# A change to a kernel

A Trainium2 kernel in raw Bass. Each change is traced through the code before it is run; then its result is given, and at the end why.

## The inputs

From the reference program:

~~~python
kernel_name = 'mk_dlrm_tower_d1_rec_r8_325c94'
~~~

The reference program's inputs, by name, type and shape:

~~~text
dense_ctx: float32 [2048, 16]
ids: int32 [2048, 40]
tbl_0: float32 [12500, 64]
tbl_1: float32 [1250, 64]
tbl_2: float32 [1250, 64]
tbl_3: float32 [125000, 64]
tbl_4: float32 [1250, 64]
tbl_5: float32 [12500, 64]
tbl_6: float32 [125000, 64]
tbl_7: float32 [1000, 64]
tbl_8: float32 [1000, 64]
tbl_9: float32 [125000, 64]
tbl_10: float32 [12500, 64]
tbl_11: float32 [1250, 64]
tbl_12: float32 [12500, 64]
tbl_13: float32 [1250, 64]
tbl_14: float32 [1000, 64]
tbl_15: float32 [1250, 64]
tbl_16: float32 [1250, 64]
tbl_17: float32 [1250, 64]
tbl_18: float32 [1250, 64]
tbl_19: float32 [1250, 64]
tbl_20: float32 [1000, 64]
tbl_21: float32 [1000, 64]
tbl_22: float32 [1250, 64]
tbl_23: float32 [1000, 64]
tbl_24: float32 [1250, 64]
tbl_25: float32 [12500, 64]
tbl_26: float32 [12500, 64]
tbl_27: float32 [1250, 64]
tbl_28: float32 [1250, 64]
tbl_29: float32 [12500, 64]
tbl_30: float32 [1250, 64]
tbl_31: float32 [1000, 64]
tbl_32: float32 [1000, 64]
tbl_33: float32 [1000, 64]
tbl_34: float32 [1000, 64]
tbl_35: float32 [1250, 64]
tbl_36: float32 [1250, 64]
tbl_37: float32 [1000, 64]
tbl_38: float32 [1000, 64]
tbl_39: float32 [1250, 64]
W_top1: float32 [796, 512]
b_top1: float32 [512]
W_top2: float32 [512, 256]
b_top2: float32 [256]
W_top3: float32 [256, 1]
L0_rec_W: float32 [780, 64, 64]
~~~

## The kernel

This version passes the check below.

~~~python
import concourse.bass as bass
import concourse.mybir as mybir
import numpy as np
from contextlib import ExitStack
B, F, D, DENSE = 2048, 40, 64, 16
N1, N2 = 512, 256
P128 = 128
GROUPS = 4
GB = B // GROUPS
TILES = GB // P128
PAIRS = F // 2
def unit_list():
    out = []
    for k in reversed(range(PAIRS)):
        out += [(k, jp) for jp in range(PAIRS - 1, k, -1)]
        if k % 2 == 0:
            out.append((k, k))
    return out
UNITS = unit_list()
NU = len(UNITS)
QUADS = NU // 2
ZT = 7
FIRST_QUADS = QUADS - 32 * (ZT // 2)
DENSE_ROW = 16
W_COLS = 2 * D
W_UNITS, W_SLOTS = 10, 3
W_LOADS = NU // W_UNITS
START = {}
for _n, (_k, _jp) in enumerate(UNITS):
    START.setdefault(_k, _n)
START[PAIRS - 1] = 0
def z_part(q):
    return (0, q) if q < FIRST_QUADS else (1 + (q - FIRST_QUADS) // 32, (q - FIRST_QUADS) % 32)
def part_end(p):
    return FIRST_QUADS + 32 * p
def z_place(block, half):
    part, at = z_part(block // 4)
    if part == 0:
        return 32 * (block % 4) + 2 * at + half, 0
    return 32 * (block % 4) + at, 2 * part - 1 + half
def unit_pairs(n):
    k, jp = UNITS[n]
    if k == jp:
        return [(0, 1, 2 * k, 2 * k + 1, False), (1, 0, 2 * k + 2, 2 * k + 3, True)]
    return [(b, h, 2 * k + b, 2 * jp + h, False) for b in range(2) for h in range(2)]
def z_slot(g, t):
    return ZT if t == 0 and g % 2 else t
U_SLOTS, P_SLOTS, STAGE_SLOTS = 3, 12, 6
BATCH = 4
PACE = 6.4
RAMP_UNITS, UNITS_PER_PAIR, PAIR_LEAD = 112, 10, 18
MLP_STEPS = N1 // P128 + N2 // P128 + 1
TOTAL = GROUPS * NU
def tr_at(m):
    g, r = divmod(m, PAIRS)
    if g == 0:
        first = START[PAIRS - 1 - r]
        return first - 0.5 + 0.01 * r if r < 9 else min(first - 4.5, PACE * m - 16)
    return RAMP_UNITS + UNITS_PER_PAIR * (m - PAIRS) + PAIR_LEAD + 0.3
def gather_after(m, i):
    if m < PAIRS:
        return 0
    return RAMP_UNITS + UNITS_PER_PAIR * (m - PAIRS) + i * UNITS_PER_PAIR // (2 * TILES)
def red_at(q):
    batch = 2 * q // BATCH
    return min((batch + 2) * BATCH - 0.5 + 0.0001 * (q % BATCH), TOTAL - 0.4 + 0.0001 * q)
def mlp_at(g, m):
    at = red_at((g + 1) * QUADS - 1)
    if g == GROUPS - 1:
        return at + 0.01 * (m + 1)
    return at + (m + 1) * BATCH + 0.1 + (BATCH if m >= 4 else 0) + (BATCH if m == 6 else 0)
def pe_order():
    steps = [(tr_at(m), ("tr", *divmod(m, PAIRS))) for m in range(GROUPS * PAIRS)]
    steps += [(n, ("main", *divmod(n, NU))) for n in range(TOTAL)]
    steps += [(red_at(q), ("red", *divmod(q, QUADS))) for q in range(GROUPS * QUADS)]
    steps += [(mlp_at(g, m), ("mlp", g, m)) for g in range(GROUPS) for m in range(MLP_STEPS)]
    return [s for _, s in sorted(steps, key=lambda x: x[0])]
PE_STEPS = pe_order()
U_USES = [s for s in PE_STEPS if s[0] != "red"]
U_AT = {s: k for k, s in enumerate(U_USES)}
ZP = 1 + ZT // 2
def act_order():
    steps = [(tr_at(m) + 0.001, ("v", *divmod(m, PAIRS))) for m in range(GROUPS * PAIRS)]
    steps += [(red_at(g * QUADS + part_end(p) - 1) + 0.001, ("z", g, p)) for g in range(GROUPS) for p in range(ZP)]
    steps += [(mlp_at(g, m) + 0.001, ("mlp", g, m)) for g in range(GROUPS) for m in range(MLP_STEPS)]
    return [s for _, s in sorted(steps, key=lambda x: x[0])]
def build(nc, ids, tables, dense_t, w_units, w1, b1, w2, b2, w3, y):
    fp32, i32 = mybir.dt.float32, mybir.dt.int32
    ALU = mybir.AluOpType
    ACT = mybir.ActivationFunctionType
    ctx = ExitStack()
    with ctx:
        def sb(name, shape, dt=fp32):
            return ctx.enter_context(nc.sbuf_tensor(name, shape, dt))
        def sem(name):
            return ctx.enter_context(nc.semaphore(name))
        V = sb("V", [P128, 2, PAIRS, GB])
        wf = sb("wf", [P128, W_SLOTS, W_UNITS * W_COLS])
        P = sb("P", [P128, P_SLOTS, 2, GB])
        z = sb("z", [P128, ZT + 1, GB])
        w1s = sb("w1s", [P128, ZT, N1])
        w2s = sb("w2s", [P128, N1 // P128, N2])
        w3s = sb("w3s", [P128, N2 // P128])
        b1s = sb("b1s", [P128, N1 // P128])
        b2s = sb("b2s", [P128, N2 // P128])
        h1 = sb("h1", [P128, N1 // P128, GB])
        h2 = sb("h2", [P128, N2 // P128, GB])
        ys = sb("ys", [P128, GB])
        stage = sb("stage", [P128, STAGE_SLOTS, TILES, P128])
        idx = sb("idx", [P128, GROUPS * TILES, F], i32)
        ident = sb("ident", [P128, P128])
        sel = sb("sel", [P128, 62])
        half = sb("half", [P128, 63])
        Ups = ctx.enter_context(nc.psum_tensor("Ups", [P128, U_SLOTS, 2, GB], fp32))
        Zps = ctx.enter_context(nc.psum_tensor("Zps", [P128, 2, GB], fp32))
        idx_loaded = sem("idx_loaded")
        consts_loaded = sem("consts_loaded")
        ident_zeroed = sem("ident_zeroed")
        ident_ready = sem("ident_ready")
        sel_zeroed = sem("sel_zeroed")
        sel_ready = sem("sel_ready")
        gathered = [sem(f"gathered{n}") for n in range(STAGE_SLOTS)]
        wf_loaded = [sem(f"wf_loaded{n}") for n in range(W_SLOTS)]
        dense_loaded = sem("dense_loaded")
        tr_done = sem("tr_done")
        main_done = sem("main_done")
        red_done = sem("red_done")
        mlp_done = sem("mlp_done")
        mul_done = sem("mul_done")
        v_done = sem("v_done")
        z_done = sem("z_done")
        mlp_out = sem("mlp_out")
        y_written = sem("y_written")
        block = ctx.enter_context(nc.Block())
        def wait(eng, s, value):
            if value > 0:
                eng.wait_ge(s, value)
        @block.sync
        def _(sp):
            sp.dma_start(idx[:, :, :], ids).then_inc(idx_loaded, 16)
            for c in range(GROUPS * W_LOADS):
                if c == W_SLOTS:
                    for dst, src in (
                        (w1s[:, :, :], w1),
                        (w2s[:, :, :], w2.rearrange("(k p) n -> p k n", p=P128)),
                        (w3s[:, :], w3),
                        (b1s[:, :], b1),
                        (b2s[:, :], b2),
                    ):
                        sp.dma_start(dst, src).then_inc(consts_loaded, 16)
                wait(sp, main_done, (c - W_SLOTS + 1) * W_UNITS)
                x = c % W_LOADS
                sp.dma_start(wf[:, c % W_SLOTS, :], w_units[:, x * W_UNITS * W_COLS:(x + 1) * W_UNITS * W_COLS]
                             ).then_inc(wf_loaded[c % W_SLOTS], 16)
            sp.wait_ge(y_written, 16 * GROUPS)
        @block.gpsimd
        def _(pool):
            pool.memset(ident[:, :], 0.0).then_inc(ident_zeroed, 1)
            pool.wait_ge(ident_zeroed, 1)
            pool.affine_select(out=ident[:, :], in_=ident[:, :], compare_op=ALU.not_equal, fill=1.0, base=0,
                               pattern=[[-1, P128]], channel_multiplier=1).then_inc(ident_ready, 1)
            pool.wait_ge(idx_loaded, 16)
            for m in range(GROUPS * PAIRS):
                g, r = divmod(m, PAIRS)
                wait(pool, tr_done, m - STAGE_SLOTS + 1)
                for t in range(TILES):
                    for f in range(2):
                        wait(pool, mul_done, gather_after(m, 2 * t + f))
                        field = 2 * (PAIRS - 1 - r) + f
                        pool.indirect_dma_start(
                            out=stage[:, m % STAGE_SLOTS, t, D * f:D * f + D], out_offset=None, in_=tables[field][:, :],
                            in_offset=bass.IndirectOffsetOnAxis(ap=idx[:, g * TILES + t, field:field + 1], axis=0),
                        ).then_inc(gathered[m % STAGE_SLOTS], 16)
        @block.scalar
        def _(act):
            for kind, g, x in act_order():
                if kind == "v":
                    m = g * PAIRS + x
                    slot = U_AT[("tr", g, x)] % U_SLOTS
                    act.wait_ge(tr_done, m + 1)
                    wait(act, mul_done, (g - 1) * NU)
                    act.copy(V[:, g % 2, PAIRS - 1 - x, :], Ups[:, slot, 0, :]).then_inc(v_done, 1)
                elif kind == "z":
                    act.wait_ge(red_done, g * QUADS + part_end(x))
                    if g and x:
                        act.wait_ge(mlp_done, (g - 1) * MLP_STEPS + 4)
                    if g > 1 and not x:
                        act.wait_ge(mlp_done, (g - 2) * MLP_STEPS + 4)
                    if x:
                        act.copy(z[:, 2 * x - 1:2 * x + 1, :], Zps[:, :, :]).then_inc(z_done, 1)
                    else:
                        act.copy(z[:, z_slot(g, 0), :], Zps[:, 0, :]).then_inc(z_done, 1)
                        act.wait_ge(z_done, g * ZP + 1)
                        act.dma_start(z[DENSE_ROW:DENSE_ROW + DENSE, z_slot(g, 0), :],
                                      dense_t[:, g * GB:(g + 1) * GB]).then_inc(dense_loaded, 16)
                else:
                    slot = U_AT[("mlp", g, x)] % U_SLOTS
                    if g == 0 and x == 0:
                        act.wait_ge(consts_loaded, 16 * 5)
                    act.wait_ge(mlp_done, g * MLP_STEPS + x + 1)
                    if x < 4:
                        act.activation(h1[:, x, :], Ups[:, slot, 0, :], ACT.Relu, bias=b1s[:, x:x + 1]
                                       ).then_inc(mlp_out, 1)
                    elif x < 6:
                        act.activation(h2[:, x - 4, :], Ups[:, slot, 0, :], ACT.Relu, bias=b2s[:, x - 4:x - 3]
                                       ).then_inc(mlp_out, 1)
                    else:
                        wait(act, y_written, 16 * g)
                        act.copy(ys[0:1, :], Ups[0:1, slot, 0, :]).then_inc(mlp_out, 1)
                        act.wait_ge(mlp_out, (g + 1) * MLP_STEPS)
                        act.dma_start(y[g * GB:(g + 1) * GB, :].rearrange("n o -> o n"), ys[0:1, :]
                                      ).then_inc(y_written, 16)
        @block.vector
        def _(dve):
            dve.memset(sel[:, :], 0.0).then_inc(sel_zeroed, 1)
            dve.wait_ge(sel_zeroed, 1)
            dve.memset(sel[0:D, 30:31], 1.0).then_inc(sel_ready, 1)
            dve.memset(sel[D:P128, 31:32], 1.0).then_inc(sel_ready, 1)
            dve.memset(half[:, :], 0.0).then_inc(sel_zeroed, 1)
            dve.wait_ge(sel_zeroed, 2)
            dve.memset(half[:, 31:32], 1.0).then_inc(sel_ready, 1)
            for n in range(TOTAL):
                g, x = divmod(n, NU)
                k, jp = UNITS[x]
                slot = U_AT[("main", g, x)] % U_SLOTS
                if k == jp:
                    v = V[:, g % 2, k:k + 2, :]
                else:
                    v = V[:, g % 2, jp:jp + 1, :].to_broadcast([P128, 2, GB])
                dve.wait_ge(main_done, n + 1)
                wait(dve, red_done, (n - P_SLOTS) // 2 + 1)
                dve.tensor_tensor(P[:, n % P_SLOTS, :, :], Ups[:, slot, :, :], v, ALU.mult).then_inc(mul_done, 1)
        @block.tensor
        def _(pe):
            pe.wait_ge(ident_ready, 1)
            pe.wait_ge(sel_ready, 3)
            def wait_slot(step):
                k = U_AT[step] - U_SLOTS
                if k < 0:
                    return
                kind, g, x = U_USES[k]
                if kind == "main":
                    pe.wait_ge(mul_done, g * NU + x + 1)
                elif kind == "tr":
                    pe.wait_ge(v_done, g * PAIRS + x + 1)
                else:
                    pe.wait_ge(mlp_out, g * MLP_STEPS + x + 1)
            for step in PE_STEPS:
                kind, g, x = step
                if kind != "red":
                    wait_slot(step)
                    slot = U_AT[step] % U_SLOTS
                if kind == "tr":
                    m = g * PAIRS + x
                    pe.wait_ge(gathered[m % STAGE_SLOTS], 16 * 2 * TILES * (m // STAGE_SLOTS + 1))
                    for t in range(TILES):
                        last = pe.transpose(Ups[:, slot, 0, P128 * t:P128 * (t + 1)], stage[:, m % STAGE_SLOTS, t, :],
                                            ident[:, :])
                    last.then_inc(tr_done, 1)
                elif kind == "main":
                    n = g * NU + x
                    k, jp = UNITS[x]
                    c, u = divmod(n, W_UNITS)
                    if u == 0:
                        pe.wait_ge(wf_loaded[c % W_SLOTS], 16 * (c // W_SLOTS + 1))
                    pe.wait_ge(v_done, g * PAIRS + PAIRS - k)
                    for strip in range(4):
                        for b in range(2):
                            rows, out = slice(D * b, D * b + D), slice(32 * strip, 32 * strip + 32)
                            pair = k + 1 if b and k == jp else k
                            at = u * W_COLS + 32 * strip
                            last = pe.matmul(Ups[out, slot, b, :], wf[rows, c % W_SLOTS, at:at + 32],
                                             V[rows, g % 2, pair, :], start=True, stop=True)
                    last.then_inc(main_done, 1)
                elif kind == "red":
                    part, at = z_part(x)
                    pe.wait_ge(mul_done, g * NU + 2 * x + 2)
                    if at == 0:
                        wait(pe, z_done, g * ZP + part)
                    for strip in range(4):
                        n = g * NU + 2 * x + strip // 2
                        out = slice(32 * strip, 32 * strip + 32)
                        start, stop = at == 0, x + 1 == part_end(part)
                        if part == 0:
                            last = pe.matmul(Zps[out, 0, :], sel[:, 30 - 2 * at:62 - 2 * at],
                                             P[:, n % P_SLOTS, strip % 2, :], start=start, stop=stop)
                            continue
                        for h in range(2):
                            rows = slice(D * h, D * h + D)
                            last = pe.matmul(Zps[out, h, :], half[rows, 31 - at:63 - at],
                                             P[rows, n % P_SLOTS, strip % 2, :], start=start, stop=stop)
                    last.then_inc(red_done, 1)
                elif x < 4:
                    if x == 0:
                        pe.wait_ge(consts_loaded, 16 * 5)
                        pe.wait_ge(dense_loaded, 16 * (g + 1))
                    for k in range(ZT):
                        if x == 0 and k in (0, ZT - 2):
                            pe.wait_ge(z_done, g * ZP + (ZP if k else ZP - 1))
                        last = pe.matmul(Ups[:, slot, 0, :], w1s[:, k, P128 * x:P128 * (x + 1)], z[:, z_slot(g, k), :],
                                         start=k == 0, stop=k == ZT - 1)
                    last.then_inc(mlp_done, 1)
                elif x < 6:
                    for k in range(4):
                        if x == 4:
                            pe.wait_ge(mlp_out, g * MLP_STEPS + k + 1)
                        last = pe.matmul(Ups[:, slot, 0, :], w2s[:, k, P128 * (x - 4):P128 * (x - 3)], h1[:, k, :],
                                         start=k == 0, stop=k == 3)
                    last.then_inc(mlp_done, 1)
                else:
                    for k in range(2):
                        pe.wait_ge(mlp_out, g * MLP_STEPS + 5 + k)
                        last = pe.matmul(Ups[0:1, slot, 0, :], w3s[:, k:k + 1], h2[:, k, :], start=k == 0, stop=k == 1)
                    last.then_inc(mlp_done, 1)
def kernel(**inputs):
    import concourse.bacc as bacc
    from concourse.bass_utils import run_bass_kernel_spmd
    W = np.asarray(inputs["L0_rec_W"])
    W1 = np.asarray(inputs["W_top1"])
    first = {}
    for i in range(F):
        first[i] = sum(F - 1 - a for a in range(i))
    wu = np.zeros((2, D, NU, 2, D), W.dtype)
    w1 = np.zeros((P128, ZT, N1), W1.dtype)
    for n in range(NU):
        for block, half, i, j, turned in unit_pairs(n):
            pair = first[i] + j - i - 1
            wu[block, :, n, half, :] = W[pair].T if turned else W[pair]
            row, tile = z_place(2 * n + block, half)
            w1[row, tile] = W1[pair]
    pairs = F * (F - 1) // 2
    w1[DENSE_ROW:DENSE_ROW + DENSE, 0] = W1[pairs:]
    arrays = {
        "ids": np.ascontiguousarray(np.asarray(inputs["ids"]).reshape(B // P128, P128, F).transpose(1, 0, 2)),
        "dense_t": np.ascontiguousarray(np.asarray(inputs["dense_ctx"]).T),
        "w_units": wu.reshape(P128, NU * W_COLS),
        "w1": w1,
        "b1": np.ascontiguousarray(np.asarray(inputs["b_top1"]).reshape(-1, P128).T),
        "w2": np.ascontiguousarray(inputs["W_top2"]),
        "b2": np.ascontiguousarray(np.asarray(inputs["b_top2"]).reshape(-1, P128).T),
        "w3": np.ascontiguousarray(np.asarray(inputs["W_top3"]).reshape(-1, P128).T),
    }
    for f in range(F):
        arrays[f"tbl_{f}"] = np.ascontiguousarray(inputs[f"tbl_{f}"])
    nc = bacc.Bacc("TRN2", target_bir_lowering=False, num_devices=1)
    t = {k: nc.dram_tensor(k, a.shape, mybir.dt.from_np(a.dtype), kind="ExternalInput").ap()
         for k, a in arrays.items()}
    y = nc.dram_tensor("y", [B, 1], mybir.dt.float32, kind="ExternalOutput").ap()
    build(nc, t["ids"], [t[f"tbl_{f}"] for f in range(F)], t["dense_t"], t["w_units"], t["w1"], t["b1"],
          t["w2"], t["b2"], t["w3"], y)
    r = run_bass_kernel_spmd(nc, [arrays], core_ids=[0])
    return r.results[0]["y"]
~~~

## The check

Each version is built for the chip and then run in the instruction-level simulator with its race detector on. The run must end, and the outputs must be finite and agree with the reference within bounds. A version can fail by a data race, a semaphore race, a deadlock, NaN or inf, wrong values, a read of memory that it has not written, or a refusal by the build. The simulator fills memory that was never written with NaN and refuses most reads of bytes that still belong to an earlier tile.

## Change 1, to the kernel above

~~~diff
--- before.py
+++ after.py
@@ -5,89 +5,149 @@
 B, F, D, DENSE = 2048, 40, 64, 16
 N1, N2 = 512, 256
 P128 = 128
-GROUPS = 4
-GB = B // GROUPS
-TILES = GB // P128
+SIZES = (512, 512, 512, 512)
+GROUPS = len(SIZES)
+GB = max(SIZES)
+FIRST_ROW = [sum(SIZES[:_g]) for _g in range(GROUPS)]
+TILES = [_s // P128 for _s in SIZES]
 PAIRS = F // 2
-def unit_list():
-    out = []
+JP = 4
+J0 = PAIRS - JP
+B_ROWS = 8
+B_PAIRS = 2 * B_ROWS * 2 * JP
+def row_items(k):
+    last = J0 if k < B_ROWS else PAIRS
+    out = [("b", k)] if k < B_ROWS else []
+    out += [("a", k, jp) for jp in range(last - 1, k, -1)]
+    return out + ([("d", k)] if k % 2 == 0 else [])
+def group_units(g):
+    out, owed = [], []
     for k in reversed(range(PAIRS)):
-        out += [(k, jp) for jp in range(PAIRS - 1, k, -1)]
-        if k % 2 == 0:
-            out.append((k, k))
-    return out
-UNITS = unit_list()
-NU = len(UNITS)
-QUADS = NU // 2
-ZT = 7
-FIRST_QUADS = QUADS - 32 * (ZT // 2)
-DENSE_ROW = 16
-W_COLS = 2 * D
-W_UNITS, W_SLOTS = 10, 3
-W_LOADS = NU // W_UNITS
-START = {}
-for _n, (_k, _jp) in enumerate(UNITS):
-    START.setdefault(_k, _n)
-START[PAIRS - 1] = 0
+        items = row_items(k)
+        if items and items[0][0] == "b":
+            owed += [("b", k, t) for t in range(TILES[g])]
+            items = items[1:]
+        for n, item in enumerate(items):
+            out.append(item)
+            if owed and (n % 2 or k == 0):
+                out.append(owed.pop(0))
+    return out[:-6] + owed + out[-6:]
+GROUP_UNITS = [group_units(_g) for _g in range(GROUPS)]
+U0 = [sum(len(_u) for _u in GROUP_UNITS[:_g]) for _g in range(GROUPS + 1)]
+UNITS = [(_g, _u) for _g in range(GROUPS) for _u in GROUP_UNITS[_g]]
+TOTAL = len(UNITS)
+A_AT = [_n for _n in range(TOTAL) if UNITS[_n][1][0] != "b"]
+B_AT = [_n for _n in range(TOTAL) if UNITS[_n][1][0] == "b"]
+A_INDEX = {_n: _a for _a, _n in enumerate(A_AT)}
+B_INDEX = {_n: _b for _b, _n in enumerate(B_AT)}
+A_ITEMS = [_u for _u in GROUP_UNITS[0] if _u[0] != "b"]
+QUADS = len(A_ITEMS) // 2
+PART = 32
+PART_ENDS = (QUADS - 2 * PART, QUADS - PART, QUADS)
+ZT = 2 * len(PART_ENDS) + 1
+H2 = ZT - 3
+DENSE_AT = ((24, 0), (56, 8))
+B0 = [sum(B_ROWS * _t for _t in TILES[:_g]) for _g in range(GROUPS + 1)]
 def z_part(q):
-    return (0, q) if q < FIRST_QUADS else (1 + (q - FIRST_QUADS) // 32, (q - FIRST_QUADS) % 32)
-def part_end(p):
-    return FIRST_QUADS + 32 * p
+    part = sum(q >= end for end in PART_ENDS)
+    return part, q - (PART_ENDS[part - 1] if part else 0)
 def z_place(block, half):
     part, at = z_part(block // 4)
-    if part == 0:
-        return 32 * (block % 4) + 2 * at + half, 0
-    return 32 * (block % 4) + at, 2 * part - 1 + half
-def unit_pairs(n):
-    k, jp = UNITS[n]
-    if k == jp:
+    return 32 * (block % 4) + at, 2 * part + half
+def unit_pairs(item):
+    k = item[1]
+    if item[0] == "d":
         return [(0, 1, 2 * k, 2 * k + 1, False), (1, 0, 2 * k + 2, 2 * k + 3, True)]
-    return [(b, h, 2 * k + b, 2 * jp + h, False) for b in range(2) for h in range(2)]
-def z_slot(g, t):
-    return ZT if t == 0 and g % 2 else t
-U_SLOTS, P_SLOTS, STAGE_SLOTS = 3, 12, 6
-BATCH = 4
-PACE = 6.4
-RAMP_UNITS, UNITS_PER_PAIR, PAIR_LEAD = 112, 10, 18
+    return [(b, h, 2 * k + b, 2 * item[2] + h, False) for b in range(2) for h in range(2)]
+U_SLOTS, P_SLOTS, PB_SLOTS, STAGE_SLOTS = 3, 8, 2, 5
+LAG = 3
 MLP_STEPS = N1 // P128 + N2 // P128 + 1
-TOTAL = GROUPS * NU
-def tr_at(m):
+W_COLS, WB_COLS = 2 * D, 2 * JP * D
+CHUNK, W_SLOTS = 10 * W_COLS, 3
+def w_layout():
+    at, place = 0, {}
+    for unit in GROUP_UNITS[0]:
+        item = unit[:2] if unit[0] == "b" else unit
+        if item in place:
+            continue
+        cols = WB_COLS if item[0] == "b" else W_COLS
+        if at % CHUNK + cols > CHUNK:
+            at += CHUNK - at % CHUNK
+        place[item] = at
+        at += cols
+    return place, -(-at // CHUNK)
+W_AT, W_LOADS = w_layout()
+def w_of(n):
+    g, unit = UNITS[n]
+    at = W_AT[unit[:2] if unit[0] == "b" else unit]
+    return g * W_LOADS + at // CHUNK, at % CHUNK
+W_LAST = {}
+for _n in range(TOTAL):
+    W_LAST[w_of(_n)[0]] = _n
+FIRST_USE = {}
+for _n in range(TOTAL):
+    _g, _u = UNITS[_n]
+    FIRST_USE.setdefault((_g, _u[1]), _n)
+    if _u[0] != "b":
+        FIRST_USE.setdefault((_g, _u[2] if _u[0] == "a" else _u[1] + 1), _n)
+def gathers(m):
+    return 2 * TILES[m // PAIRS]
+def stage_index(m):
     g, r = divmod(m, PAIRS)
-    if g == 0:
-        first = START[PAIRS - 1 - r]
-        return first - 0.5 + 0.01 * r if r < 9 else min(first - 4.5, PACE * m - 16)
-    return RAMP_UNITS + UNITS_PER_PAIR * (m - PAIRS) + PAIR_LEAD + 0.3
+    return g * (PAIRS - JP) + r - JP
+def ring_count(m):
+    g, r = divmod(m, PAIRS)
+    if r < JP:
+        return sum(gathers(x * PAIRS + r) for x in range(g + 1))
+    return sum(gathers(x) for x in range(m + 1)
+               if x % PAIRS >= JP and (stage_index(m) - stage_index(x)) % STAGE_SLOTS == 0)
+RAMP_UNITS, PAIR_LEAD = 112, 8
+def pace(m):
+    return RAMP_UNITS + (m - PAIRS) * (TOTAL // GROUPS) // PAIRS
 def gather_after(m, i):
     if m < PAIRS:
         return 0
-    return RAMP_UNITS + UNITS_PER_PAIR * (m - PAIRS) + i * UNITS_PER_PAIR // (2 * TILES)
+    return pace(m) + (pace(m + 1) - pace(m)) * i // gathers(m)
+def tr_at(m):
+    g, r = divmod(m, PAIRS)
+    first = FIRST_USE[g, PAIRS - 1 - r]
+    if g == 0:
+        return first - 0.5 + 0.01 * r if r < 9 else min(first - 4.5, 6.4 * m - 16)
+    return min(pace(m) + PAIR_LEAD + 10.3, first - 1.5 + 0.01 * r)
 def red_at(q):
-    batch = 2 * q // BATCH
-    return min((batch + 2) * BATCH - 0.5 + 0.0001 * (q % BATCH), TOTAL - 0.4 + 0.0001 * q)
+    return min(A_AT[2 * q + 1] + LAG + 0.1, TOTAL - 0.4 + 0.0001 * q)
+def ztr_at(g):
+    return B_AT[B0[g + 1] - 1] + 5.2
 def mlp_at(g, m):
     at = red_at((g + 1) * QUADS - 1)
-    if g == GROUPS - 1:
-        return at + 0.01 * (m + 1)
-    return at + (m + 1) * BATCH + 0.1 + (BATCH if m >= 4 else 0) + (BATCH if m == 6 else 0)
+    return at + 0.01 * (m + 1) if g == GROUPS - 1 else int(at) + (m + 1 + (m >= 4) + (m == 6)) * 4 + 0.6
 def pe_order():
     steps = [(tr_at(m), ("tr", *divmod(m, PAIRS))) for m in range(GROUPS * PAIRS)]
-    steps += [(n, ("main", *divmod(n, NU))) for n in range(TOTAL)]
+    steps += [(n, ("main", UNITS[n][0], n)) for n in range(TOTAL)]
     steps += [(red_at(q), ("red", *divmod(q, QUADS))) for q in range(GROUPS * QUADS)]
+    steps += [(ztr_at(g), ("ztr", g, 0)) for g in range(GROUPS)]
     steps += [(mlp_at(g, m), ("mlp", g, m)) for g in range(GROUPS) for m in range(MLP_STEPS)]
     return [s for _, s in sorted(steps, key=lambda x: x[0])]
 PE_STEPS = pe_order()
 U_USES = [s for s in PE_STEPS if s[0] != "red"]
 U_AT = {s: k for k, s in enumerate(U_USES)}
-ZP = 1 + ZT // 2
 def act_order():
-    steps = [(tr_at(m) + 0.001, ("v", *divmod(m, PAIRS))) for m in range(GROUPS * PAIRS)]
-    steps += [(red_at(g * QUADS + part_end(p) - 1) + 0.001, ("z", g, p)) for g in range(GROUPS) for p in range(ZP)]
-    steps += [(mlp_at(g, m) + 0.001, ("mlp", g, m)) for g in range(GROUPS) for m in range(MLP_STEPS)]
+    steps = [(tr_at(m) + 0.00001, ("v", *divmod(m, PAIRS))) for m in range(GROUPS * PAIRS)]
+    steps += [(red_at(g * QUADS + end - 1) + 0.00001, ("z", g, p)) for g in range(GROUPS)
+              for p, end in enumerate(PART_ENDS)]
+    steps += [(ztr_at(g) + 0.00001, ("zb", g, 0)) for g in range(GROUPS)]
+    steps += [(mlp_at(g, m) + 0.00001, ("mlp", g, m)) for g in range(GROUPS) for m in range(MLP_STEPS)]
     return [s for _, s in sorted(steps, key=lambda x: x[0])]
+ACT_STEPS = act_order()
+Z_STEPS = [s for s in ACT_STEPS if s[0] in ("z", "zb")]
+Z_COUNT = {s: n + 1 for n, s in enumerate(Z_STEPS)}
+def z_tiles(step):
+    return (ZT - 1,) if step[0] == "zb" else (2 * step[2], 2 * step[2] + 1)
 def build(nc, ids, tables, dense_t, w_units, w1, b1, w2, b2, w3, y):
     fp32, i32 = mybir.dt.float32, mybir.dt.int32
     ALU = mybir.AluOpType
     ACT = mybir.ActivationFunctionType
+    AX = mybir.AxisListType
     ctx = ExitStack()
     with ctx:
         def sb(name, shape, dt=fp32):
@@ -95,24 +155,24 @@
         def sem(name):
             return ctx.enter_context(nc.semaphore(name))
         V = sb("V", [P128, 2, PAIRS, GB])
-        wf = sb("wf", [P128, W_SLOTS, W_UNITS * W_COLS])
+        VN = sb("VN", [P128, 2, GB // P128, WB_COLS])
+        wf = sb("wf", [P128, W_SLOTS, CHUNK])
         P = sb("P", [P128, P_SLOTS, 2, GB])
-        z = sb("z", [P128, ZT + 1, GB])
+        PB = sb("PB", [P128, PB_SLOTS, 2, WB_COLS])
+        zB = sb("zB", [P128, GB // P128, B_PAIRS])
+        z = sb("z", [P128, ZT, GB])
         w1s = sb("w1s", [P128, ZT, N1])
         w2s = sb("w2s", [P128, N1 // P128, N2])
         w3s = sb("w3s", [P128, N2 // P128])
         b1s = sb("b1s", [P128, N1 // P128])
         b2s = sb("b2s", [P128, N2 // P128])
         h1 = sb("h1", [P128, N1 // P128, GB])
-        h2 = sb("h2", [P128, N2 // P128, GB])
-        ys = sb("ys", [P128, GB])
-        stage = sb("stage", [P128, STAGE_SLOTS, TILES, P128])
-        idx = sb("idx", [P128, GROUPS * TILES, F], i32)
+        stage = sb("stage", [P128, STAGE_SLOTS, GB // P128, P128])
+        idx = sb("idx", [P128, B // P128, F], i32)
         ident = sb("ident", [P128, P128])
-        sel = sb("sel", [P128, 62])
-        half = sb("half", [P128, 63])
-        Ups = ctx.enter_context(nc.psum_tensor("Ups", [P128, U_SLOTS, 2, GB], fp32))
-        Zps = ctx.enter_context(nc.psum_tensor("Zps", [P128, 2, GB], fp32))
+        sel = sb("sel", [P128, 63])
+        Ups = ctx.enter_context(nc.psum_tensor("Ups", [P128, U_SLOTS, 2, 512], fp32))
+        Zps = ctx.enter_context(nc.psum_tensor("Zps", [P128, 2, 512], fp32))
         idx_loaded = sem("idx_loaded")
         consts_loaded = sem("consts_loaded")
         ident_zeroed = sem("ident_zeroed")
@@ -120,13 +180,16 @@
         sel_zeroed = sem("sel_zeroed")
         sel_ready = sem("sel_ready")
         gathered = [sem(f"gathered{n}") for n in range(STAGE_SLOTS)]
+        natural = [sem(f"natural{n}") for n in range(JP)]
         wf_loaded = [sem(f"wf_loaded{n}") for n in range(W_SLOTS)]
         dense_loaded = sem("dense_loaded")
         tr_done = sem("tr_done")
         main_done = sem("main_done")
         red_done = sem("red_done")
+        ztr_done = sem("ztr_done")
         mlp_done = sem("mlp_done")
         mul_done = sem("mul_done")
+        b_done = sem("b_done")
         v_done = sem("v_done")
         z_done = sem("z_done")
         mlp_out = sem("mlp_out")
@@ -135,6 +198,15 @@
         def wait(eng, s, value):
             if value > 0:
                 eng.wait_ge(s, value)
+        def natural_rows(m, t):
+            g, r = divmod(m, PAIRS)
+            if r < JP:
+                at = P128 * (JP - 1 - r)
+                return VN[:, g % 2, t, at:at + P128]
+            return stage[:, stage_index(m) % STAGE_SLOTS, t, :]
+        def landed(m):
+            r = m % PAIRS
+            return natural[r] if r < JP else gathered[stage_index(m) % STAGE_SLOTS]
         @block.sync
         def _(sp):
             sp.dma_start(idx[:, :, :], ids).then_inc(idx_loaded, 16)
@@ -148,9 +220,10 @@
                         (b2s[:, :], b2),
                     ):
                         sp.dma_start(dst, src).then_inc(consts_loaded, 16)
-                wait(sp, main_done, (c - W_SLOTS + 1) * W_UNITS)
+                if c >= W_SLOTS:
+                    sp.wait_ge(main_done, W_LAST[c - W_SLOTS] + 1)
                 x = c % W_LOADS
-                sp.dma_start(wf[:, c % W_SLOTS, :], w_units[:, x * W_UNITS * W_COLS:(x + 1) * W_UNITS * W_COLS]
+                sp.dma_start(wf[:, c % W_SLOTS, :], w_units[:, x * CHUNK:(x + 1) * CHUNK]
                              ).then_inc(wf_loaded[c % W_SLOTS], 16)
             sp.wait_ge(y_written, 16 * GROUPS)
         @block.gpsimd
@@ -162,155 +235,194 @@
             pool.wait_ge(idx_loaded, 16)
             for m in range(GROUPS * PAIRS):
                 g, r = divmod(m, PAIRS)
-                wait(pool, tr_done, m - STAGE_SLOTS + 1)
-                for t in range(TILES):
+                if r == 0 and g > 1:
+                    pool.wait_ge(mul_done, U0[g - 1])
+                if r >= JP and stage_index(m) >= STAGE_SLOTS:
+                    before = stage_index(m) - STAGE_SLOTS
+                    pool.wait_ge(tr_done, before // (PAIRS - JP) * PAIRS + before % (PAIRS - JP) + JP + 1)
+                for t in range(TILES[g]):
                     for f in range(2):
                         wait(pool, mul_done, gather_after(m, 2 * t + f))
                         field = 2 * (PAIRS - 1 - r) + f
                         pool.indirect_dma_start(
-                            out=stage[:, m % STAGE_SLOTS, t, D * f:D * f + D], out_offset=None, in_=tables[field][:, :],
-                            in_offset=bass.IndirectOffsetOnAxis(ap=idx[:, g * TILES + t, field:field + 1], axis=0),
-                        ).then_inc(gathered[m % STAGE_SLOTS], 16)
+                            out=natural_rows(m, t)[:, D * f:D * f + D], out_offset=None, in_=tables[field][:, :],
+                            in_offset=bass.IndirectOffsetOnAxis(
+                                ap=idx[:, FIRST_ROW[g] // P128 + t, field:field + 1], axis=0),
+                        ).then_inc(landed(m), 16)
         @block.scalar
         def _(act):
-            for kind, g, x in act_order():
+            for step in ACT_STEPS:
+                kind, g, x = step
+                rows = SIZES[g]
                 if kind == "v":
-                    m = g * PAIRS + x
                     slot = U_AT[("tr", g, x)] % U_SLOTS
-                    act.wait_ge(tr_done, m + 1)
-                    wait(act, mul_done, (g - 1) * NU)
-                    act.copy(V[:, g % 2, PAIRS - 1 - x, :], Ups[:, slot, 0, :]).then_inc(v_done, 1)
+                    act.wait_ge(tr_done, g * PAIRS + x + 1)
+                    if g > 1:
+                        act.wait_ge(mul_done, U0[g - 1])
+                    act.copy(V[:, g % 2, PAIRS - 1 - x, :rows], Ups[:, slot, 0, :rows]).then_inc(v_done, 1)
                 elif kind == "z":
-                    act.wait_ge(red_done, g * QUADS + part_end(x))
-                    if g and x:
+                    act.wait_ge(red_done, g * QUADS + PART_ENDS[x])
+                    if g:
                         act.wait_ge(mlp_done, (g - 1) * MLP_STEPS + 4)
-                    if g > 1 and not x:
-                        act.wait_ge(mlp_done, (g - 2) * MLP_STEPS + 4)
-                    if x:
-                        act.copy(z[:, 2 * x - 1:2 * x + 1, :], Zps[:, :, :]).then_inc(z_done, 1)
-                    else:
-                        act.copy(z[:, z_slot(g, 0), :], Zps[:, 0, :]).then_inc(z_done, 1)
-                        act.wait_ge(z_done, g * ZP + 1)
-                        act.dma_start(z[DENSE_ROW:DENSE_ROW + DENSE, z_slot(g, 0), :],
-                                      dense_t[:, g * GB:(g + 1) * GB]).then_inc(dense_loaded, 16)
+                    if g and 2 * x == H2:
+                        act.wait_ge(y_written, 16 * g)
+                    act.copy(z[:, 2 * x:2 * x + 2, :rows], Zps[:, :, :rows]).then_inc(z_done, 1)
+                    if x == 0:
+                        act.wait_ge(z_done, Z_COUNT[step])
+                        for at, n in DENSE_AT:
+                            act.dma_start(z[at:at + 8, 0, :rows], dense_t[n:n + 8, FIRST_ROW[g]:FIRST_ROW[g] + rows]
+                                          ).then_inc(dense_loaded, 16)
+                elif kind == "zb":
+                    slot = U_AT[("ztr", g, 0)] % U_SLOTS
+                    act.wait_ge(ztr_done, g + 1)
+                    if g:
+                        act.wait_ge(mlp_done, (g - 1) * MLP_STEPS + 4)
+                    act.copy(z[:, ZT - 1, :rows], Ups[:, slot, 0, :rows]).then_inc(z_done, 1)
                 else:
                     slot = U_AT[("mlp", g, x)] % U_SLOTS
+                    out = Ups[:, slot, 0, :rows]
                     if g == 0 and x == 0:
                         act.wait_ge(consts_loaded, 16 * 5)
                     act.wait_ge(mlp_done, g * MLP_STEPS + x + 1)
                     if x < 4:
-                        act.activation(h1[:, x, :], Ups[:, slot, 0, :], ACT.Relu, bias=b1s[:, x:x + 1]
-                                       ).then_inc(mlp_out, 1)
+                        act.activation(h1[:, x, :rows], out, ACT.Relu, bias=b1s[:, x:x + 1]).then_inc(mlp_out, 1)
                     elif x < 6:
-                        act.activation(h2[:, x - 4, :], Ups[:, slot, 0, :], ACT.Relu, bias=b2s[:, x - 4:x - 3]
+                        act.activation(z[:, H2 + x - 4, :rows], out, ACT.Relu, bias=b2s[:, x - 4:x - 3]
                                        ).then_inc(mlp_out, 1)
                     else:
-                        wait(act, y_written, 16 * g)
-                        act.copy(ys[0:1, :], Ups[0:1, slot, 0, :]).then_inc(mlp_out, 1)
+                        act.copy(z[0:1, H2, :rows], out[0:1, :]).then_inc(mlp_out, 1)
                         act.wait_ge(mlp_out, (g + 1) * MLP_STEPS)
-                        act.dma_start(y[g * GB:(g + 1) * GB, :].rearrange("n o -> o n"), ys[0:1, :]
+                        act.dma_start(y[FIRST_ROW[g]:FIRST_ROW[g] + rows, :].rearrange("n o -> o n"), z[0:1, H2, :rows]
                                       ).then_inc(y_written, 16)
         @block.vector
         def _(dve):
             dve.memset(sel[:, :], 0.0).then_inc(sel_zeroed, 1)
             dve.wait_ge(sel_zeroed, 1)
-            dve.memset(sel[0:D, 30:31], 1.0).then_inc(sel_ready, 1)
-            dve.memset(sel[D:P128, 31:32], 1.0).then_inc(sel_ready, 1)
-            dve.memset(half[:, :], 0.0).then_inc(sel_zeroed, 1)
-            dve.wait_ge(sel_zeroed, 2)
-            dve.memset(half[:, 31:32], 1.0).then_inc(sel_ready, 1)
+            dve.memset(sel[:, 31:32], 1.0).then_inc(sel_ready, 1)
+            def row_sums(n):
+                g, (_, k, t) = UNITS[n]
+                i = B_INDEX[n]
+                at = 4 * JP * (B_ROWS - 1 - k)
+                dve.wait_ge(mul_done, n + 1)
+                wait(dve, ztr_done, g)
+                dve.tensor_reduce(zB[:, t, at:at + 4 * JP],
+                                  PB[:, i % PB_SLOTS, :, :].rearrange("p b (j e) -> p (b j) e", e=D), AX.X, ALU.add
+                                  ).then_inc(b_done, 1)
+            owed = None
             for n in range(TOTAL):
-                g, x = divmod(n, NU)
-                k, jp = UNITS[x]
-                slot = U_AT[("main", g, x)] % U_SLOTS
-                if k == jp:
-                    v = V[:, g % 2, k:k + 2, :]
+                g, unit = UNITS[n]
+                rows, slot, k = SIZES[g], U_AT[("main", g, n)] % U_SLOTS, unit[1]
+                dve.wait_ge(main_done, n + 1)
+                if unit[0] == "b":
+                    wait(dve, b_done, B_INDEX[n] - PB_SLOTS + 1)
+                    v = VN[:, g % 2, unit[2]:unit[2] + 1, :].to_broadcast([P128, 2, WB_COLS])
+                    dve.tensor_tensor(PB[:, B_INDEX[n] % PB_SLOTS, :, :], Ups[:, slot, :, :], v, ALU.mult
+                                      ).then_inc(mul_done, 1)
                 else:
-                    v = V[:, g % 2, jp:jp + 1, :].to_broadcast([P128, 2, GB])
-                dve.wait_ge(main_done, n + 1)
-                wait(dve, red_done, (n - P_SLOTS) // 2 + 1)
-                dve.tensor_tensor(P[:, n % P_SLOTS, :, :], Ups[:, slot, :, :], v, ALU.mult).then_inc(mul_done, 1)
+                    if unit[0] == "d":
+                        v = V[:, g % 2, k:k + 2, :rows]
+                    else:
+                        v = V[:, g % 2, unit[2]:unit[2] + 1, :rows].to_broadcast([P128, 2, rows])
+                    wait(dve, red_done, (A_INDEX[n] - P_SLOTS) // 2 + 1)
+                    dve.tensor_tensor(P[:, A_INDEX[n] % P_SLOTS, :, :rows], Ups[:, slot, :, :rows], v, ALU.mult
+                                      ).then_inc(mul_done, 1)
+                if owed is not None:
+                    row_sums(owed)
+                owed = n if unit[0] == "b" else None
         @block.tensor
         def _(pe):
             pe.wait_ge(ident_ready, 1)
-            pe.wait_ge(sel_ready, 3)
+            pe.wait_ge(sel_ready, 1)
             def wait_slot(step):
-                k = U_AT[step] - U_SLOTS
-                if k < 0:
+                at = U_AT[step] - U_SLOTS
+                if at < 0:
                     return
-                kind, g, x = U_USES[k]
+                kind, g, x = U_USES[at]
                 if kind == "main":
-                    pe.wait_ge(mul_done, g * NU + x + 1)
+                    pe.wait_ge(mul_done, x + 1)
                 elif kind == "tr":
                     pe.wait_ge(v_done, g * PAIRS + x + 1)
+                elif kind == "ztr":
+                    pe.wait_ge(z_done, Z_COUNT[("zb", g, 0)])
                 else:
                     pe.wait_ge(mlp_out, g * MLP_STEPS + x + 1)
             for step in PE_STEPS:
                 kind, g, x = step
+                size = SIZES[g]
                 if kind != "red":
                     wait_slot(step)
                     slot = U_AT[step] % U_SLOTS
                 if kind == "tr":
                     m = g * PAIRS + x
-                    pe.wait_ge(gathered[m % STAGE_SLOTS], 16 * 2 * TILES * (m // STAGE_SLOTS + 1))
-                    for t in range(TILES):
-                        last = pe.transpose(Ups[:, slot, 0, P128 * t:P128 * (t + 1)], stage[:, m % STAGE_SLOTS, t, :],
-                                            ident[:, :])
+                    pe.wait_ge(landed(m), 16 * ring_count(m))
+                    for t in range(TILES[g]):
+                        last = pe.transpose(Ups[:, slot, 0, P128 * t:P128 * (t + 1)], natural_rows(m, t), ident[:, :])
                     last.then_inc(tr_done, 1)
                 elif kind == "main":
-                    n = g * NU + x
-                    k, jp = UNITS[x]
-                    c, u = divmod(n, W_UNITS)
-                    if u == 0:
-                        pe.wait_ge(wf_loaded[c % W_SLOTS], 16 * (c // W_SLOTS + 1))
+                    unit = UNITS[x][1]
+                    k = unit[1]
+                    c, at = w_of(x)
+                    pe.wait_ge(wf_loaded[c % W_SLOTS], 16 * (c // W_SLOTS + 1))
                     pe.wait_ge(v_done, g * PAIRS + PAIRS - k)
                     for strip in range(4):
+                        out = slice(32 * strip, 32 * strip + 32)
                         for b in range(2):
-                            rows, out = slice(D * b, D * b + D), slice(32 * strip, 32 * strip + 32)
-                            pair = k + 1 if b and k == jp else k
-                            at = u * W_COLS + 32 * strip
-                            last = pe.matmul(Ups[out, slot, b, :], wf[rows, c % W_SLOTS, at:at + 32],
-                                             V[rows, g % 2, pair, :], start=True, stop=True)
+                            rows = slice(D * b, D * b + D)
+                            if unit[0] == "b":
+                                r0 = P128 * unit[2] + 32 * strip
+                                last = pe.matmul(Ups[out, slot, b, :], V[rows, g % 2, k, r0:r0 + 32],
+                                                 wf[rows, c % W_SLOTS, at:at + WB_COLS], start=True, stop=True)
+                            else:
+                                field = k + 1 if unit[0] == "d" and b else k
+                                last = pe.matmul(Ups[out, slot, b, :size],
+                                                 wf[rows, c % W_SLOTS, at + 32 * strip:at + 32 * strip + 32],
+                                                 V[rows, g % 2, field, :size], start=True, stop=True)
                     last.then_inc(main_done, 1)
                 elif kind == "red":
                     part, at = z_part(x)
-                    pe.wait_ge(mul_done, g * NU + 2 * x + 2)
+                    second = A_AT[2 * (g * QUADS + x) + 1]
+                    pe.wait_ge(mul_done, second + 1)
                     if at == 0:
-                        wait(pe, z_done, g * ZP + part)
+                        copied = ("z", g, part - 1) if part else ("z", g - 1, len(PART_ENDS) - 1)
+                        wait(pe, z_done, Z_COUNT.get(copied, 0))
                     for strip in range(4):
-                        n = g * NU + 2 * x + strip // 2
+                        a = 2 * (g * QUADS + x) + strip // 2
                         out = slice(32 * strip, 32 * strip + 32)
-                        start, stop = at == 0, x + 1 == part_end(part)
-                        if part == 0:
-                            last = pe.matmul(Zps[out, 0, :], sel[:, 30 - 2 * at:62 - 2 * at],
-                                             P[:, n % P_SLOTS, strip % 2, :], start=start, stop=stop)
-                            continue
                         for h in range(2):
                             rows = slice(D * h, D * h + D)
-                            last = pe.matmul(Zps[out, h, :], half[rows, 31 - at:63 - at],
-                                             P[rows, n % P_SLOTS, strip % 2, :], start=start, stop=stop)
+                            last = pe.matmul(Zps[out, h, :size], sel[rows, 31 - at:63 - at],
+                                             P[rows, a % P_SLOTS, strip % 2, :size],
+                                             start=at == 0, stop=x + 1 == PART_ENDS[part])
                     last.then_inc(red_done, 1)
+                elif kind == "ztr":
+                    pe.wait_ge(b_done, B0[g + 1])
+                    for t in range(TILES[g]):
+                        last = pe.transpose(Ups[:, slot, 0, P128 * t:P128 * (t + 1)], zB[:, t, :], ident[:, :])
+                    last.then_inc(ztr_done, 1)
                 elif x < 4:
                     if x == 0:
                         pe.wait_ge(consts_loaded, 16 * 5)
-                        pe.wait_ge(dense_loaded, 16 * (g + 1))
-                    for k in range(ZT):
-                        if x == 0 and k in (0, ZT - 2):
-                            pe.wait_ge(z_done, g * ZP + (ZP if k else ZP - 1))
-                        last = pe.matmul(Ups[:, slot, 0, :], w1s[:, k, P128 * x:P128 * (x + 1)], z[:, z_slot(g, k), :],
-                                         start=k == 0, stop=k == ZT - 1)
+                        pe.wait_ge(dense_loaded, 16 * len(DENSE_AT) * (g + 1))
+                    ready = [s for s in Z_STEPS if s[1] == g]
+                    tiles = [(s, k) for s in ready for k in z_tiles(s)]
+                    for n, (s, k) in enumerate(tiles):
+                        if x == 0:
+                            pe.wait_ge(z_done, Z_COUNT[s])
+                        last = pe.matmul(Ups[:, slot, 0, :size], w1s[:, k, P128 * x:P128 * (x + 1)], z[:, k, :size],
+                                         start=n == 0, stop=n == ZT - 1)
                     last.then_inc(mlp_done, 1)
                 elif x < 6:
                     for k in range(4):
                         if x == 4:
                             pe.wait_ge(mlp_out, g * MLP_STEPS + k + 1)
-                        last = pe.matmul(Ups[:, slot, 0, :], w2s[:, k, P128 * (x - 4):P128 * (x - 3)], h1[:, k, :],
-                                         start=k == 0, stop=k == 3)
+                        last = pe.matmul(Ups[:, slot, 0, :size], w2s[:, k, P128 * (x - 4):P128 * (x - 3)],
+                                         h1[:, k, :size], start=k == 0, stop=k == 3)
                     last.then_inc(mlp_done, 1)
                 else:
                     for k in range(2):
                         pe.wait_ge(mlp_out, g * MLP_STEPS + 5 + k)
-                        last = pe.matmul(Ups[0:1, slot, 0, :], w3s[:, k:k + 1], h2[:, k, :], start=k == 0, stop=k == 1)
+                        last = pe.matmul(Ups[0:1, slot, 0, :size], w3s[:, k:k + 1], z[:, H2 + k, :size],
+                                         start=k == 0, stop=k == 1)
                     last.then_inc(mlp_done, 1)
 def kernel(**inputs):
     import concourse.bacc as bacc
@@ -319,21 +431,29 @@
     W1 = np.asarray(inputs["W_top1"])
     first = {}
     for i in range(F):
-        first[i] = sum(F - 1 - a for a in range(i))
-    wu = np.zeros((2, D, NU, 2, D), W.dtype)
+        first[i] = sum(F - 1 - a for a in range(i)) - i - 1
+    wu = np.zeros((2, D, W_LOADS * CHUNK), W.dtype)
     w1 = np.zeros((P128, ZT, N1), W1.dtype)
-    for n in range(NU):
-        for block, half, i, j, turned in unit_pairs(n):
-            pair = first[i] + j - i - 1
-            wu[block, :, n, half, :] = W[pair].T if turned else W[pair]
+    for n, item in enumerate(A_ITEMS):
+        for block, half, i, j, turned in unit_pairs(item):
+            at = W_AT[item] + D * half
+            wu[block, :, at:at + D] = W[first[i] + j].T if turned else W[first[i] + j]
             row, tile = z_place(2 * n + block, half)
-            w1[row, tile] = W1[pair]
+            w1[row, tile] = W1[first[i] + j]
+    for k in range(B_ROWS):
+        for b in range(2):
+            for j in range(2 * JP):
+                pair = first[2 * k + b] + 2 * J0 + j
+                at = W_AT["b", k] + D * j
+                wu[b, :, at:at + D] = W[pair]
+                w1[4 * JP * (B_ROWS - 1 - k) + 2 * JP * b + j, ZT - 1] = W1[pair]
     pairs = F * (F - 1) // 2
-    w1[DENSE_ROW:DENSE_ROW + DENSE, 0] = W1[pairs:]
+    for at, n in DENSE_AT:
+        w1[at:at + 8, 0] = W1[pairs + n:pairs + n + 8]
     arrays = {
         "ids": np.ascontiguousarray(np.asarray(inputs["ids"]).reshape(B // P128, P128, F).transpose(1, 0, 2)),
         "dense_t": np.ascontiguousarray(np.asarray(inputs["dense_ctx"]).T),
-        "w_units": wu.reshape(P128, NU * W_COLS),
+        "w_units": wu.reshape(P128, W_LOADS * CHUNK),
         "w1": w1,
         "b1": np.ascontiguousarray(np.asarray(inputs["b_top1"]).reshape(-1, P128).T),
         "w2": np.ascontiguousarray(inputs["W_top2"]),
~~~

### Trace

1. Hunks in order.
   - Header: `SIZES`, `row_items`, `group_units` with unit kinds "a", "d", "b"; new `PART_ENDS`, `z_place`, `DENSE_AT`.
   - Ring sizes: `P_SLOTS` 8, `PB_SLOTS` 2, `STAGE_SLOTS` 5. Weight chunks come from `w_layout`, `w_of`, `W_LAST`.
   - Schedules: `tr_at`, `red_at`, `ztr_at`, `mlp_at`; `Z_COUNT`.
   - Buffers: `VN`, `PB`, `zB` added; `h2`, `ys`, `half` and one `z` slot removed. PSUM shapes are unchanged.
   - Semaphores: `natural[4]`, `ztr_done`, `b_done` added.
   - Queues: SP waits on `W_LAST`; Pool gathers four pairs per group into `VN`; ACT gains "zb" and reuses `z[H2]`; DVE gains `row_sums`; PE gains "b" mains and "ztr".
   - Host: repacked `wu`, `w1`, dense rows.

2. Space, in bytes per partition: V 81920, VN 16384, wf 15360, P 32768, PB 8192, zB 2048, z 14336, w1s 14336, w2s 4096, w3s+b1s+b2s 32, h1 8192, stage 10240, idx 2560, ident 512, sel 252. The sum is 211228. About 208 KiB (212992) is usable, and the old list sums to 211476, so it fits. PSUM is 6 banks of `Ups` plus 2 of `Zps`, which is 8.

3. Unit counts. The old "a" units number 190; 8×4 move out, leaving 158, and with 10 "d" there are 168. `QUADS` = 84, `PART_ENDS` = (20, 52, 84), `ZT` = 7, `H2` = 4. There are 32 "b" units, so a group has 200 units and `U0` = 0, 200, 400, 600. Row 7 has 8 items and pops its four "b" units after items 1, 3, 5, 7. Row 0 gives a b a b a b a b from 180, so the last "b" is 187. `owed` is empty at the end.

4. Are the "b" values the right pairs? `natural_rows` puts pair 19 at column 384 and pair 16 at 0, so `VN` column 64j holds field 32+j. The host puts `W[first[2k+b] + 32 + j]` at 64j, and `first` already has `- i - 1`. The matmul takes `V[rows, g % 2, k, r0:r0 + 32]` as stationary (K=64, M=32) and 512 weight columns as moving, filling one bank on one quadrant. The result is rows by e, and the product with `VN` matches it. The rearrange merges b (step 512) with j (step 64, count 8), so it is a regular pattern. Output index 16(7−k)+8b+j equals the `w1` row for tile 6. Correct.

5. The "a" reduction: `sel[rows, 31 - at:63 - at]` puts the one at output row `at`; strip is 2(n%2)+b and h picks the tile, as in `z_place`. Part 0 uses rows 0..19 of each strip; 20..31 get zeros from the matmul. Dense rows 24..31 and 56..63 are therefore free, and `w1` puts W1 there. No overlap.

6. `VN` lifetime. Could DVE read before a gather lands? PE waits `landed(m)` at 16·8·(g+1) for each of r = 0..3, transposes, ACT raises `v_done`, the main waits on it, and DVE waits on `main_done`. Could group 2's gathers overwrite group 0's rows? Pool does `pool.wait_ge(mul_done, U0[g - 1])`, which is 200, after every group-0 product. Every group-0 transpose also precedes those. Mixed increments on `natural[0]`: group 1's gathers need `mul_done` ≥ 112, long after PE passed the group-0 wait. Closed.

7. Stage ring. Index 5 (m=9) waits `tr_done` ≥ 0+0+5 = 5, i.e. tr 4, which read slot 0. Index 16 (m=24) waits for index 11, m=15, so count 16. `ring_count` sums eight gathers per use of that slot, up to and including m. PE's tr order is monotone: −0.5, −0.49, 1.52, 3.53, ..., 35.5, 45.5, 54.4, 60.8, ..., 105.6, then 130.3. Counts agree.

8. Weight ring. A "b" weight (512 columns) is reused over four units with six "a" units (768 columns) between in rows 7..1, so its last use comes no later than chunk c+1. Load c+3 waits `W_LAST[c - W_SLOTS] + 1`, so no block is overwritten early and no cycle arises. Returning to chunk c after c+1 only repeats a met wait. Any padding columns would be loaded zeros and never used.

9. DVE hazards. `PB`: the product raises `mul_done`, and `row_sums` waits `mul_done, n + 1`, which the same-engine read needs, as the Trainium skill says in its VectorE page that the drain makes no read-after-write safe. Reuse: unit i waits `b_done` ≥ i−1; for i=2 that is reduction 0, issued after the "a" unit following it. `owed` is never lost, since the next unit's product is followed by `row_sums(owed)`, and the last unit is no "b". `zB`: group g waits `ztr_done` ≥ g, so old rows are read.

10. P ring and deadlock. A product with index a ≥ 8 waits for red (a−8)//2, placed at `A_AT[a-7]`+3.1 for even a, before main a. A red waits on a product about three units back. At the end the reds sit at 799.6+0.0001q, still ascending. `U_SLOTS` waits reach three uses back, all resolved by steps placed earlier. Pool's group-1 gather for m=20 waits up to `mul_done` 121 or less, while its tr is at 130.3. No cycle.

11. z order in group 0: z0 at about 42, z1 near 120, zb at 192.2, z2 at 202.1, so counts 1, 2, 3, 4, then 4g+ the same. The first-layer loop goes over tiles 0,1,2,3,6,4,5, waiting on each `Z_COUNT`; start at n=0 and stop at n=6. Red of part 0 in group 1 is at 204.1 and waits for z2 of group 0 at 202.1; PE cannot open `Zps` before it is copied.

12. Does reuse of `z[4]`, `z[5]` as h2 race? ACT writes them after `mlp_done` g·7+5, when the first four layer steps have read z. The final copy into `z[0:1, H2]` waits `mlp_done` g·7+7, after the last read of h2. The y DMA waits `mlp_out` 7(g+1). Next group's z2 does `act.wait_ge(y_written, 16 * g)`. mlp positions run 206.6 to 238.6, before z0 of the next group at 242, so ACT's wait on `mlp_done` is met by earlier PE steps.

13. Dense: two DMAs follow the wait on the z0 copy; PE waits `16 * len(DENSE_AT) * (g + 1)` = 32, the full total. The next copy to z tile 0 waits for the four mlp steps that read it, which followed that wait. Ordered.

14. PSUM. "ztr" uses one `Ups` slot; its successor three uses later waits `Z_COUNT[("zb", g, 0)]`. "ztr" itself waits `b_done` 32(g+1); the last row sum follows unit 188, before position 192.2. Its transposes target bank 0 of the slot, as tr does. All of `zB` is written: 8 rows × 16 columns × 4 tiles. Engines meet a slot only in turn.

15. Builder forms: `tensor_reduce(..., AX.X, ALU.add)` passes axis before op; its signature is not printed, so nothing is concluded from it.

16. Weighing: no step leaves an open fault. The riskiest access is the direct DVE read of `VN`, closed by the `landed(m)` wait through `v_done` and `main_done`, with reuse closed by `pool.wait_ge(mul_done, U0[g - 1])`. Next is the h2/y reuse of z, closed by `y_written`. The forecast is that it passes.

Verdict before the run: it passes the check (chance of passing: 86 in 100).

### Result

The version passed the check.

## Why change 1 passed

A near version was refused by the build:

~~~text
AssertionError: ran out of SBUF while allocating tensor stage (dt.float32[128, 5, 4, 128]); need 10240B, have 2816B (base=226528, top=229344)
  line 469, in kernel: build(nc, t["ids"], [t[f"tbl_{f}"] for f in range(F)], t["dense_t"], t["w_units"], t["w1"], t["b1"],
  line 170, in build: stage = sb("stage", [P128, STAGE_SLOTS, GB // P128, P128])
  line 153, in sb: return ctx.enter_context(nc.sbuf_tensor(name, shape, dt))
~~~

From that version to this one (the hunks that bear on the fault; one other is left out):

~~~diff
--- before.py
+++ after.py
@@ -46,4 +46,5 @@
 PART_ENDS = (QUADS - 2 * PART, QUADS - PART, QUADS)
 ZT = 2 * len(PART_ENDS) + 1
+H2 = ZT - 3
 DENSE_AT = ((24, 0), (56, 8))
 B0 = [sum(B_ROWS * _t for _t in TILES[:_g]) for _g in range(GROUPS + 1)]
@@ -59,5 +60,5 @@
         return [(0, 1, 2 * k, 2 * k + 1, False), (1, 0, 2 * k + 2, 2 * k + 3, True)]
     return [(b, h, 2 * k + b, 2 * item[2] + h, False) for b in range(2) for h in range(2)]
-U_SLOTS, P_SLOTS, PB_SLOTS, STAGE_SLOTS = 3, 10, 2, 5
+U_SLOTS, P_SLOTS, PB_SLOTS, STAGE_SLOTS = 3, 8, 2, 5
 LAG = 3
 MLP_STEPS = N1 // P128 + N2 // P128 + 1
@@ -167,5 +168,4 @@
         b2s = sb("b2s", [P128, N2 // P128])
         h1 = sb("h1", [P128, N1 // P128, GB])
-        h2 = sb("h2", [P128, N2 // P128, GB])
         stage = sb("stage", [P128, STAGE_SLOTS, GB // P128, P128])
         idx = sb("idx", [P128, B // P128, F], i32)
@@ -265,4 +265,6 @@
                     if g:
                         act.wait_ge(mlp_done, (g - 1) * MLP_STEPS + 4)
+                    if g and 2 * x == H2:
+                        act.wait_ge(y_written, 16 * g)
                     act.copy(z[:, 2 * x:2 * x + 2, :rows], Zps[:, :, :rows]).then_inc(z_done, 1)
                     if x == 0:
@@ -286,12 +288,10 @@
                         act.activation(h1[:, x, :rows], out, ACT.Relu, bias=b1s[:, x:x + 1]).then_inc(mlp_out, 1)
                     elif x < 6:
-                        if x == 4:
-                            wait(act, y_written, 16 * g)
-                        act.activation(h2[:, x - 4, :rows], out, ACT.Relu, bias=b2s[:, x - 4:x - 3]
+                        act.activation(z[:, H2 + x - 4, :rows], out, ACT.Relu, bias=b2s[:, x - 4:x - 3]
                                        ).then_inc(mlp_out, 1)
                     else:
-                        act.copy(h2[0:1, 0, :rows], out[0:1, :]).then_inc(mlp_out, 1)
+                        act.copy(z[0:1, H2, :rows], out[0:1, :]).then_inc(mlp_out, 1)
                         act.wait_ge(mlp_out, (g + 1) * MLP_STEPS)
-                        act.dma_start(y[FIRST_ROW[g]:FIRST_ROW[g] + rows, :].rearrange("n o -> o n"), h2[0:1, 0, :rows]
+                        act.dma_start(y[FIRST_ROW[g]:FIRST_ROW[g] + rows, :].rearrange("n o -> o n"), z[0:1, H2, :rows]
                                       ).then_inc(y_written, 16)
         @block.vector
@@ -422,5 +422,5 @@
                     for k in range(2):
                         pe.wait_ge(mlp_out, g * MLP_STEPS + 5 + k)
-                        last = pe.matmul(Ups[0:1, slot, 0, :size], w3s[:, k:k + 1], h2[:, k, :size],
+                        last = pe.matmul(Ups[0:1, slot, 0, :size], w3s[:, k:k + 1], z[:, H2 + k, :size],
                                          start=k == 0, stop=k == 1)
                     last.then_inc(mlp_done, 1)
~~~

The easiest break is SBUF space. The near version was refused while allocating `stage`: 10240 B needed, 2816 B left, so 7424 B short, and `idx`, `ident` and `sel` (2560 + 512 + 252 = 3324 B) still had to follow.

The lines that differ free the room. `P_SLOTS` goes from 10 to 8, which gives back 2 × 4096 = 8192 B. Dropping `h2 = sb("h2", ...)` gives back 4096 B. Neither alone is enough: 8192 B leaves 768 B after `stage`, and 4096 B does not reach `stage`. Together they move the base of `stage` from 226528 to 214240, and the list then ends near 227804, below `top=229344`. The rule comes from the message; the Trainium skill's SBUF page gives nearly the same budget, 224 KiB less 16 KiB of scratch (the message's `top` is 32 B under 224 KiB).

Removing `h2` puts its data in `z[:, H2 + x - 4, :rows]`. That is sound because ACT writes it after `mlp_done` passes the first four steps, which read `z`, and the next group's copy into those tiles waits `act.wait_ge(y_written, 16 * g)`. Fewer `P` slots are covered by `wait(dve, red_done, (A_INDEX[n] - P_SLOTS) // 2 + 1)`. No run shows a version without those waits (not run).

On a chip. No chip run of this version is shown, and a pass in the simulator leaves that open.

The trace in hindsight. Step 2 decided it: its sum of 211228 B recounts exactly, as does 211476 B for the old list, and both lie under the usable space of about 212,800 B. Step 12 closed the reuse of `z` that pays for dropping `h2`, with `mlp_done` and `y_written`; step 10 covered the smaller `P` ring. No step's conclusion is false, though the 32 in step 13 holds for group 0 only; the wait is for 32(g+1). Step 15 rested on an unprinted signature for `tensor_reduce`, and the pass settles that the call is accepted.

To carry over. When a change adds SBUF buffers to a nearly full kernel, add every tensor in bytes against the usable limit, and for a buffer folded into another, find the waits that order the old readers before the new writes and the new readers before the next refill.
